# A change to a kernel

A Trainium2 kernel in raw Bass. Each change is traced through the code before it is run; then its result is given, and at the end why.

## The kernel

This version passes the check below. Parts that the changes do not touch are left out, as marked.

~~~python
from contextlib import ExitStack
import concourse.bass as bass
from concourse import mybir
ALU = mybir.AluOpType
ACT = mybir.ActivationFunctionType
AX = mybir.AxisListType
F32 = mybir.dt.float32
F32R = mybir.dt.float32r
I32 = mybir.dt.int32
U32 = mybir.dt.uint32
P = 128
EPS = 1e-5
NONE, SR, TSR, NR, EMPTY = range(5)
ROUTES = 4
def build_cond_mlp(nc, x, cond, w1_nr, b1_nr, w2_nr, b2_nr, w1_tsr, b1_tsr, w2_tsr, b2_tsr,
                   w1_sr, b1_sr, w2_sr, b2_sr, w3_sr, b3_sr, gamma, beta, out):
    B, T, H = x.shape
    KT = H // P
    HT = w1_sr.shape[1] // P
    PER = 512 // T
    TT = PER * T // P
    ROWS = P // PER
    SLOTS = B // PER + ROUTES - 1
    MIN_GROUPS = B // PER
    NROWS = B * ROWS
    POOL_TT = TT - 1
    assert KT == 2 and HT == 4 and TT * ROWS == T and TT == 4 and B % PER == 0
    with ExitStack() as ctx:
        def sb(name, shape, dt=F32):
            return ctx.enter_context(nc.sbuf_tensor(name, shape, dt))
        def sem(name):
            return ctx.enter_context(nc.semaphore(name))
# ... lines 33 to 48 left out
        gamma_b = sb("gamma_b", [P, H])
        beta_b = sb("beta_b", [P, H])
# ... lines 51 to 58 left out
        before = sb("before", [B, ROUTES])
# ... lines 60 to 62 left out
        over = sb("over", [B, ROUTES, PER])
        over_before = sb("over_before", [B, ROUTES, PER])
        base = sb("base", [B, 1])
        rank_of = sb("rank_of", [B, ROUTES])
        rank = sb("rank", [B, 1])
        full = sb("full", [B, PER])
        passed = sb("passed", [B, PER])
        nth = sb("nth", [B, 1])
        in_place = sb("in_place", [B, 1])
        slot_id = sb("slot_id", [B, SLOTS])
        in_slot = sb("in_slot", [B, SLOTS])
        row_place = sb("row_place", [B, P])
        row_val = sb("row_val", [B, P])
        row_at = sb("row_at", [B, P])
        load_idx = sb("load_idx", [P, SLOTS], I32)
        store_idx = sb("store_idx", [P, SLOTS], I32)
        groups = sb("groups", [1, ROUTES])
        zeros = sb("zeros", [1, ROUTES])
        ends = sb("ends", [1, ROUTES])
        ended = sb("ended", [1, SLOTS, ROUTES])
        cls_f = sb("cls_f", [1, SLOTS])
        cls_tab = sb("cls_tab", [1, SLOTS], I32)
        xs = [sb(f"xs{s}", [P, TT, H]) for s in range(SLOTS)]
# ... lines 86 to 97 left out
        def psum(name, banks):
            return ctx.enter_context(nc.psum_tensor(name, [P, banks, 512], F32))
        ps_x = psum("ps_x", KT)
        ps_a = [psum(f"ps_a{m}", 1) for m in range(2)]
        ps_b = psum("ps_b", 1)
        ps_f = psum("ps_f", 2)
        ps_z = psum("ps_z", 1)
# ... lines 105 to 109 left out
        consts = sem("consts")
        pool_step = sem("pool_step")
        zeroed = sem("zeroed")
        dve_step = sem("dve_step")
        own_done = sem("own_done")
        counts_ps = sem("counts_ps")
        place_done = sem("place_done")
        rows_ps = sem("rows_ps")
        load_idx_done = sem("load_idx_done")
        store_idx_done = sem("store_idx_done")
        tab_done = sem("tab_done")
        rows_t = sem("rows_t")
        bias_done = sem("bias_done")
# ... lines 123 to 129 left out
        x_loaded = [sem(f"x_loaded{s}") for s in range(SLOTS)]
# ... lines 131 to 143 left out
        rstd_done = sem("rstd_done")
        z_done = sem("z_done")
        gam_pool, gam_dve = sem("gam_pool"), sem("gam_dve")
        o_pool, o_dve = sem("o_pool"), sem("o_dve")
        stored = [sem(f"stored{s}") for s in range(SLOTS)]
        CONSTS = 10
        WARM = 10
        EARLY = 3
        HID = 6
        SHORT, SHORT_STEP = (4, 6), (4, 2)
        def w_part(raw, src, hi, lo):
            return raw, src.rearrange("(k p) n -> p k n", p=P), hi, lo
        def w1_part(lo, hi, src):
            return w_part(w1_raw[:, :, lo:hi], src, w1_hi[:, :, lo:hi], w1_lo[:, :, lo:hi])
        def wf_part(n, route, src):
            cols = slice(route * KT * H, (route + 1) * KT * H)
            return w_part(wf_raw[:, n], src, wf_hi[:, cols].rearrange("p (k n) -> p k n", k=KT),
                          wf_lo[:, cols].rearrange("p (k n) -> p k n", k=KT))
        W_L1 = [w1_part(0, 512, w1_sr), w_part(w2_raw[:, :, :], w2_sr, w2_hi[:, :, :], w2_lo[:, :, :]),
                w1_part(512, 768, w1_tsr), w1_part(768, 1024, w1_nr)]
        W_F = [wf_part(0, SR, w3_sr), wf_part(1, TSR, w2_tsr), wf_part(2, NR, w2_nr)]
        L1_COL = {SR: 0, TSR: 512, NR: 768}
        L1_WAIT = {SR: 1, TSR: 3, NR: 4}
        def upto_x(g):
            return g + 2
        counts_pt = ps_a[0][0:B, 0, 0:ROUTES]
        ranks_pt = ps_a[0][0:B, 0, ROUTES:2 * ROUTES]
        rows_pt = ps_b[:, 0, 0:SLOTS]
        bias_pt = ps_a[1][:, 0, 0:16]
        block = ctx.enter_context(nc.Block())
        def spread(row, tiles):
            return row[:, :].rearrange("p (a h) -> p a h", a=1).broadcast_to([P, tiles, H])
        def load_classes(eng, name):
            regs = [eng.alloc_register(f"{name}{s}") for s in range(SLOTS)]
            eng.load(regs, cls_tab[0:1, 0:SLOTS])
            return [eng.snap(r, min_val=0, max_val=EMPTY) for r in regs]
        def each_step(eng, cls, step, finish):
            for s in range(SLOTS + 1):
                if s < MIN_GROUPS:
                    step(s)
                elif s < SLOTS:
                    with eng.If(cls[s] > NR):
                        if s == MIN_GROUPS:
                            finish(s - 1)
                        else:
                            with eng.If(cls[s - 1] < EMPTY):
                                finish(s - 1)
                            with eng.Else():
                                pass
                    with eng.Else():
                        step(s)
                else:
                    with eng.If(cls[s - 1] < EMPTY):
                        finish(s - 1)
                    with eng.Else():
                        pass
        def if_next(eng, cls, s, part):
            if s + 1 < MIN_GROUPS:
                part(s + 1)
            elif s + 1 < SLOTS:
                with eng.If(cls[s + 1] < EMPTY):
                    part(s + 1)
                with eng.Else():
                    pass
        @block.sync
        def _(sp):
            sp.dma_start(cond_col[:, :], cond.rearrange("(b a) -> b a", a=1)).then_inc(cond_in, 16)
            for i in (0, 1):
                sp.dma_start(W_L1[i][0], W_L1[i][1]).then_inc(w_in[i], 16)
            sp.dma_start(W_F[0][0], W_F[0][1]).then_inc(w_in[4], 16)
            sp.wait_ge(zeroed, 2)
            for r, b in ((SR, b3_sr), (TSR, b2_tsr), (NR, b2_nr)):
                sp.dma_start(bf_raw[:, r * H:(r + 1) * H], b.rearrange("(a n) -> a n", a=1).broadcast_to([2, H])
                             ).then_inc(bf_in, 16)
            for dst, b in ((gamma_b, gamma), (beta_b, beta)):
                sp.dma_start(dst[:, :], b.rearrange("(a n) -> a n", a=1).broadcast_to([P, H])
                             ).then_inc(bcast_in, 16)
            sp.wait_ge(x_loaded[0], 16)
            for i in (2, 3):
                sp.dma_start(W_L1[i][0], W_L1[i][1]).then_inc(w_in[i], 16)
            for i in (1, 2):
                sp.dma_start(W_F[i][0], W_F[i][1]).then_inc(w_in[4 + i], 16)
            sp.wait_ge(tab_done, 1)
            cls = load_classes(sp, "sp_cls")
            for s in range(MIN_GROUPS - 1):
                sp.wait_ge(stored[s], 16)
            for s in reversed(range(MIN_GROUPS, SLOTS)):
                with sp.If(cls[s] < EMPTY):
                    sp.wait_ge(stored[s], 16)
                with sp.Else():
                    pass
            sp.wait_ge(stored[MIN_GROUPS - 1], 16)
        @block.gpsimd
        def _(pool):
            nc.gpsimd.iota(route_id[:, :], [[-1, ROUTES]], base=NR, channel_multiplier=0,
                           allow_small_or_imprecise_dtypes=True).then_inc(consts, 1)
            nc.gpsimd.memset(ones_b[:, :], 1.0).then_inc(consts, 1)
            nc.gpsimd.memset(tri[:, :], 1.0).then_inc(pool_step, 1)
            nc.gpsimd.memset(bias_rows[:, :], 0.0).then_inc(zeroed, 1)
            pool.wait_ge(pool_step, 1)
            nc.gpsimd.affine_select(out=tri[:, :], in_=tri[:, :], compare_op=ALU.is_ge, fill=0.0,
                                    base=-1, pattern=[[1, B]], channel_multiplier=-1).then_inc(consts, 1)
            nc.gpsimd.iota(steps_of[:, :, :], [[0, ROUTES], [PER, PER]], base=0, channel_multiplier=0,
                           allow_small_or_imprecise_dtypes=True).then_inc(consts, 1)
            nc.gpsimd.iota(full[:, :], [[PER, PER]], base=PER, channel_multiplier=0,
                           allow_small_or_imprecise_dtypes=True).then_inc(consts, 1)
            nc.gpsimd.iota(slot_id[:, :], [[1, SLOTS]], base=0, channel_multiplier=0,
                           allow_small_or_imprecise_dtypes=True).then_inc(consts, 1)
            nc.gpsimd.iota(row_place[:, :], [[1, PER], [0, ROWS]], base=0, channel_multiplier=0,
                           allow_small_or_imprecise_dtypes=True).then_inc(consts, 1)
            nc.gpsimd.iota(row_val[:, :], [[0, PER], [1, ROWS]], base=-NROWS, channel_multiplier=ROWS,
                           allow_small_or_imprecise_dtypes=True).then_inc(consts, 1)
            nc.gpsimd.iota(minus_row[:, :], [[0, 1]], base=0, channel_multiplier=-1,
                           allow_small_or_imprecise_dtypes=True).then_inc(consts, 1)
            nc.gpsimd.memset(ident[:, :], 0.0).then_inc(pool_step, 1)
            pool.wait_ge(pool_step, 2)
            nc.gpsimd.affine_select(out=ident[:, :], in_=ident[:, :], compare_op=ALU.not_equal, fill=1.0,
                                    base=0, pattern=[[-1, P]], channel_multiplier=1).then_inc(consts, 1)
            nc.gpsimd.memset(bf_raw[:, :], 0.0).then_inc(zeroed, 1)
            nc.gpsimd.memset(half[:, :], -0.5).then_inc(pool_step, 1)
            x_rows = x.rearrange("b (q t) h -> (b q) (t h)", t=TT)
            out_rows = out.rearrange("b (q t) h -> (b q) (t h)", t=TT)
            def gather(s):
                nc.gpsimd.indirect_dma_start(
                    out=xs[s][:, :, :].rearrange("p t h -> p (t h)"), out_offset=None, in_=x_rows,
                    in_offset=bass.IndirectOffsetOnAxis(ap=load_idx[:, s:s + 1], axis=0)
                ).then_inc(x_loaded[s], 16)
            pool.wait_ge(load_idx_done, 1)
            for s in range(EARLY):
                gather(s)
            none = slice(NONE * KT * H, (NONE + 1) * KT * H)
            for w in (wf_hi, wf_lo):
                nc.gpsimd.memset(w[:, none].bitcast(F32), 0.0).then_inc(wf_lo_done, 1)
            for i, (raw, _, hi, lo) in enumerate(W_F):
                pool.wait_ge(wf_hi_done, i + 1)
                nc.gpsimd.tensor_tensor(lo.rearrange("p k n -> p (k n)"), raw.rearrange("p k n -> p (k n)"),
                                        hi.bitcast(F32).rearrange("p k n -> p (k n)"), ALU.subtract
                                        ).then_inc(wf_lo_done, 1)
            for s in range(EARLY, SLOTS):
                gather(s)
            pool.wait_ge(bcast_in, 16 * 2)
            nc.gpsimd.tensor_scalar(gamma_b[:, :], gamma_b[:, :], float(H) ** 0.5, None, ALU.mult
                                    ).then_inc(gamma_done, 1)
            pool.wait_ge(gamma_done, 1)
            pool.wait_ge(pool_step, 3)
            pool.wait_ge(tab_done, 1)
            cls = load_classes(pool, "pool_cls")
            last_row = pool.alloc_register("last_row")
            pool.reg_mov(last_row, NROWS - 1)
            def root(g):
                pool.wait_ge(mv_done, g + 1)
                nc.gpsimd.tensor_tensor(rstd[:, g, :], hvar[:, g, :], half[:, :], ALU.pow).then_inc(rstd_step, 1)
            def shifted(g):
                pool.wait_ge(rstd_step, g + 1)
                nc.gpsimd.tensor_tensor(shift[:, g, :], rstd[:, g, :], neg_mean[:, g, :], ALU.mult
                                        ).then_inc(rstd_done, 1)
            def times_gamma(g, n):
                tiles = xs[g][:, 0:n, :]
                pool.wait_ge(z_done, TT * g + (TT if n == POOL_TT else n))
                nc.gpsimd.tensor_tensor(tiles, tiles, spread(gamma_b, n), ALU.mult).then_inc(gam_pool, 1)
            def plus_beta(g, n):
                tiles = xs[g][:, 0:n, :]
                pool.wait_ge(gam_pool, g + 1)
                nc.gpsimd.tensor_tensor(tiles, tiles, spread(beta_b, n), ALU.add).then_inc(o_pool, 1)
            def scatter(g, last):
                if g == 0:
                    pool.wait_ge(store_idx_done, 1)
                if not last:
                    pool.wait_ge(o_pool, g + 1)
                pool.wait_ge(o_dve, 2 * (g + 1))
                nc.gpsimd.indirect_dma_start(
                    out=out_rows, out_offset=bass.IndirectOffsetOnAxis(ap=store_idx[:, g:g + 1], axis=0),
                    in_=xs[g][:, :, :].rearrange("p t h -> p (t h)"), in_offset=None,
                    bounds_check=last_row, oob_is_err=False).then_inc(stored[g], 16)
            def pool_group(g):
                if g > 0:
                    times_gamma(g - 1, POOL_TT)
                root(g)
                shifted(g)
                if g > 0:
                    plus_beta(g - 1, POOL_TT)
                    scatter(g - 1, False)
            def pool_step_of(s):
                if s > 0:
                    pool_group(s - 1)
            def pool_finish(g):
                times_gamma(g - 1, 2)
                root(g)
                plus_beta(g - 1, 2)
                scatter(g - 1, False)
                scatter(g, True)
            each_step(pool, cls, pool_step_of, pool_finish)
        @block.scalar
        def _(act):
            act.wait_ge(zeroed, 1)
            for row, b in ((4 * SR, b1_sr), (4 * TSR, b1_tsr), (4 * NR, b1_nr), (14, b2_sr)):
                n = b.shape[0] // P
                act.dma_start(bias_rows[row:row + n, :], b.rearrange("(m p) -> m p", p=P)).then_inc(rows_in, 16)
            act.wait_ge(consts, CONSTS)
            nc.scalar.activation(warm[:, :], ident[0:1, 0:1], ACT.Gelu)
            def w_high(i):
                act.wait_ge(w_in[i], 16)
                nc.scalar.activation(W_L1[i][2], W_L1[i][0], ACT.Copy).then_inc(w_hi_done, 1)
            def wf_high(i):
                act.wait_ge(w_in[4 + i], 16)
                nc.scalar.activation(W_F[i][2], W_F[i][0], ACT.Copy).then_inc(wf_hi_done, 1)
            def other_routes():
                for i in (2, 3):
                    w_high(i)
                for i in (1, 2):
                    wf_high(i)
            def x_high(g):
                act.wait_ge(xT_ready, upto_x(g))
                nc.scalar.activation(x_hi[g % 2][:, :, :], ps_x[:, :, :], ACT.Copy).then_inc(x_hi_done, 1)
            def gelu(bank, hi, bias, nth, count):
                act.wait_ge(mm_ready, nth)
                nc.scalar.activation(hi, bank, ACT.Gelu, bias=bias)
                nc.scalar.activation(bank, bank, ACT.Gelu, bias=bias).then_inc(gelu_done, count)
            def z(g, t, dst):
                nc.scalar.activation(dst, xs[g][:, t, :], ACT.Identity, bias=shift[:, g, t:t + 1],
                                     scale=rstd[:, g, t:t + 1]).then_inc(z_done, 1)
            def normed(g):
                act.wait_ge(rstd_done, g + 1)
                if g > 0:
                    act.wait_ge(o_dve, 2 * g)
                z(g, TT - 1, ps_z[:, 0, 0:H])
                for t in range(TT - 1):
                    z(g, t, xs[g][:, t, :])
            def normed_second(g):
                act.wait_ge(rstd_done, g + 1)
                for t in range(TT):
                    z(g, t, xs[g][:, t, :] if t < 2 else ps_a[0][:, 0, (t - 2) * H:(t - 1) * H])
            w_high(0)
            w_high(1)
            wf_high(0)
            act.wait_ge(bf_in, 16 * 3)
            nc.scalar.activation(bf_round[:, :], bf_raw[:, :], ACT.Copy).then_inc(bf_rounded, 1)
            for kt in range(KT):
                act.wait_ge(xT_ready, kt + 1)
                nc.scalar.activation(x_hi[0][:, kt, :], ps_x[:, kt, :], ACT.Copy).then_inc(x_hi_done, 1)
            act.wait_ge(bias_done, 1)
            act.wait_ge(tab_done, 1)
            cls = load_classes(act, "act_cls")
            def act_step(s):
                f = f_hi[s % 2]
                if s > 0:
# ... lines 390 to 404 left out
                with act.Else():
# ... lines 406 to 412 left out
                            x_high(1)
                    if s >= 2:
                        normed(s - 2)
            each_step(act, cls, act_step, lambda g: normed_second(g - 1))
        @block.vector
        def _(dve):
            step = [0]
            def chain(ins):
                step[0] += 1
                ins.then_inc(dve_step, 1)
                dve.wait_ge(dve_step, step[0])
            nc.vector.memset(zeros[:, :], 0.0)
            nc.vector.memset(bf_parts[:, :].bitcast(F32), 0.0)
# ... lines 426 to 428 left out
            chain(nc.vector.tensor_scalar(key[:, :], cond_col[:, :].bitcast(U32), float(NR), None, ALU.min))
            dve.wait_ge(consts, CONSTS)
            nc.vector.tensor_scalar(own[:, :], route_id[:, :], key[:, 0:1], None, ALU.is_equal
                                    ).then_inc(own_done, 1)
            nc.vector.tensor_scalar(before[:, :], route_id[:, :], key[:, 0:1], None, ALU.is_gt)
            dve.wait_ge(own_done, 1)
            dve.wait_ge(counts_ps, 1)
            nc.vector.tensor_tensor(rank_of[:, :], ranks_pt, own[:, :], ALU.mult).then_inc(dve_step, 1)
            nc.vector.tensor_tensor(
                over[:, :, :], counts_pt.rearrange("b (r a) -> b r a", a=1).broadcast_to([B, ROUTES, PER]),
                steps_of[:, :, :], ALU.is_gt).then_inc(dve_step, 1)
            step[0] += 2
            dve.wait_ge(dve_step, step[0] - 1)
            nc.vector.tensor_reduce(rank[:, :], rank_of[:, :], AX.X, ALU.add).then_inc(dve_step, 1)
            dve.wait_ge(dve_step, step[0])
            nc.vector.tensor_tensor(
                over_before[:, :, :], over[:, :, :],
                before[:, :].rearrange("b (r a) -> b r a", a=1).broadcast_to([B, ROUTES, PER]), ALU.mult
            ).then_inc(dve_step, 1)
            step[0] += 2
            dve.wait_ge(dve_step, step[0] - 1)
            nc.vector.tensor_scalar(passed[:, :], full[:, :], rank[:, 0:1], None, ALU.is_le).then_inc(dve_step, 1)
            dve.wait_ge(dve_step, step[0])
            nc.vector.tensor_reduce(base[:, :], over_before[:, :, :], AX.XY, ALU.add).then_inc(dve_step, 1)
            step[0] += 2
            dve.wait_ge(dve_step, step[0] - 1)
            chain(nc.vector.tensor_reduce(nth[:, :], passed[:, :], AX.X, ALU.add))
            chain(nc.vector.scalar_tensor_tensor(out=in_place[:, :], in0=nth[:, :], scalar=-float(PER),
                                                 in1=rank[:, :], op0=ALU.mult, op1=ALU.add))
            nc.vector.tensor_scalar(in_slot[:, :], slot_id[:, :], base[:, 0:1], nth[:, 0:1],
                                    ALU.subtract, ALU.is_equal).then_inc(place_done, 1)
            nc.vector.scalar_tensor_tensor(out=row_at[:, :], in0=row_place[:, :], scalar=in_place[:, 0:1],
                                           in1=row_val[:, :], op0=ALU.is_equal, op1=ALU.mult
                                           ).then_inc(place_done, 1)
            chain(nc.vector.tensor_reduce(groups[:, :], over[0:1, :, :], AX.X, ALU.add))
            chain(nc.vector.tensor_tensor_scan(ends[:, :], groups[:, :], zeros[:, :], 0.0, ALU.add, ALU.add))
            dve.wait_ge(rows_ps, 1)
            nc.vector.tensor_scalar(load_idx[:, :], rows_pt, float(NROWS), float(NROWS - 1), ALU.add, ALU.min
                                    ).then_inc(load_idx_done, 1)
            nc.vector.tensor_scalar(store_idx[:, :], rows_pt, float(NROWS), None, ALU.add
                                    ).then_inc(store_idx_done, 1)
            for r in range(ROUTES):
                nc.vector.tensor_scalar(ended[:, :, r], slot_id[0:1, :], ends[:, r:r + 1], None, ALU.is_ge
                                        ).then_inc(dve_step, 1)
            step[0] += ROUTES
            dve.wait_ge(dve_step, step[0])
            chain(nc.vector.tensor_reduce(cls_f[:, :], ended[:, :, :], AX.X, ALU.add))
            nc.vector.tensor_copy(cls_tab[:, :], cls_f[:, :]).then_inc(tab_done, 1)
            dve.wait_ge(rows_t, 1)
            nc.vector.tensor_copy(bias_cols[:, :], bias_pt).then_inc(bias_done, 1)
            def w_low(i):
                dve.wait_ge(w_hi_done, i + 1)
                nc.vector.tensor_tensor(W_L1[i][3], W_L1[i][0], W_L1[i][2].bitcast(F32), ALU.subtract
                                        ).then_inc(w_lo_done, 1)
            def x_low(g):
                dve.wait_ge(x_hi_done, upto_x(g))
                nc.vector.tensor_tensor(x_lo[g % 2][:, :, :], ps_x[:, :, :], x_hi[g % 2][:, :, :].bitcast(F32),
                                        ALU.subtract).then_inc(x_lo_done, 1)
            def low(bank, hi, lo, nth, count):
                dve.wait_ge(gelu_done, nth)
                nc.vector.tensor_tensor(lo, bank, hi.bitcast(F32), ALU.subtract).then_inc(low_done, count)
            def whole_y(g):
                dve.wait_ge(f_ready, 2 * g + 2)
                nc.vector.tensor_tensor(xs[g][:, :, :], ps_f[:, :, :].rearrange("p b (t h) -> p (b t) h", t=2),
                                        xs[g][:, :, :], ALU.add).then_inc(y_done, 1)
                dve.wait_ge(y_done, g + 1)
                for t in range(TT):
                    nc.vector.bn_stats(stats[:, t, :], xs[g][:, t, :]).then_inc(bn_done, 1)
            def last_y(g):
                for b in range(2):
                    tiles = ps_x[:, b, :].rearrange("p (t h) -> p t h", t=2)
                    dve.wait_ge(f_ready, 2 * g + b + 1)
                    nc.vector.tensor_tensor(tiles, tiles, xs[g][:, 2 * b:2 * b + 2, :], ALU.add).then_inc(y_last, 1)
                    dve.wait_ge(y_last, b + 1)
                    for t in range(2):
                        nc.vector.bn_stats(stats[:, 2 * b + t, :], ps_x[:, b, t * H:(t + 1) * H]
                                           ).then_inc(bn_done, 1)
            def moments(g):
                mean_e, m2_e, mean_o, m2_o = (stats[:, :, c] for c in (1, 2, 4, 5))
                dve.wait_ge(bn_done, TT * g + TT)
                nc.vector.tensor_tensor(diff[:, :], mean_e, mean_o, ALU.subtract).then_inc(agg_step, 1)
                nc.vector.tensor_tensor(m2[:, :], m2_e, m2_o, ALU.add).then_inc(agg_step, 1)
                nc.vector.tensor_scalar(mean_h[:, :], mean_e, -0.5, None, ALU.mult).then_inc(agg_step, 1)
                dve.wait_ge(agg_step, 4 * g + 1)
                nc.vector.scalar_tensor_tensor(out=diff2[:, :], in0=diff[:, :], scalar=H / 4.0, in1=diff[:, :],
                                               op0=ALU.mult, op1=ALU.mult).then_inc(agg_step, 1)
                dve.wait_ge(agg_step, 4 * g + 3)
                nc.vector.scalar_tensor_tensor(out=neg_mean[:, g, :], in0=mean_o, scalar=-0.5, in1=mean_h[:, :],
                                               op0=ALU.mult, op1=ALU.add)
                dve.wait_ge(agg_step, 4 * g + 4)
                nc.vector.scalar_tensor_tensor(out=hvar[:, g, :], in0=m2[:, :], scalar=H * EPS, in1=diff2[:, :],
                                               op0=ALU.add, op1=ALU.add).then_inc(mv_done, 1)
            def gamma_beta(g, tiles, out_tiles, n):
                dve.wait_ge(z_done, TT * g + (1 if n == 1 else TT))
                nc.vector.tensor_tensor(tiles, tiles, spread(gamma_b, n), ALU.mult).then_inc(gam_dve, 1)
                dve.wait_ge(gam_dve, g + 1)
                nc.vector.tensor_tensor(out_tiles, tiles, spread(beta_b, n), ALU.add).then_inc(o_dve, 2)
            def gamma_beta_one(g):
                gamma_beta(g, ps_z[:, :, 0:H], xs[g][:, TT - 1:TT, :], 1)
            def gamma_beta_two(g):
                gamma_beta(g, ps_a[0][:, 0, :].rearrange("p (t h) -> p t h", t=2), xs[g][:, 2:TT, :], 2)
            def middle(g):
                whole_y(g)
                moments(g)
            def final(g):
                def tile(t):
                    return ps_x[:, t // 2, (t % 2) * H:(t % 2 + 1) * H]
                last_y(g)
                moments(g)
                dve.wait_ge(mv_done, g + 1)
                for t in range(TT):
                    nc.vector.scalar_tensor_tensor(out=tile(t), in0=tile(t), scalar=neg_mean[:, g, t:t + 1],
                                                   in1=gamma_b[:, :], op0=ALU.add, op1=ALU.mult).then_inc(u_last, 1)
                gamma_beta_two(g - 1)
                dve.wait_ge(rstd_step, g + 1)
                for t in range(TT):
                    dve.wait_ge(u_last, t + 1)
                    ins = nc.vector.scalar_tensor_tensor(out=xs[g][:, t, :], in0=tile(t),
                                                         scalar=rstd[:, g, t:t + 1], in1=beta_b[:, :],
                                                         op0=ALU.mult, op1=ALU.add)
                ins.then_inc(o_dve, 2)
            w_low(0)
            dve.wait_ge(bf_rounded, 1)
# ... lines 552 to 554 left out
            for kt in range(KT):
                dve.wait_ge(x_hi_done, kt + 1)
                nc.vector.tensor_tensor(x_lo[0][:, kt, :], ps_x[:, kt, :], x_hi[0][:, kt, :].bitcast(F32),
                                        ALU.subtract).then_inc(x_lo_done, 1)
            w_low(1)
            dve.wait_ge(tab_done, 1)
            cls = load_classes(dve, "dve_cls")
            def norm_part(s):
                if s >= 1:
                    middle(s - 1)
                if s == 2:
                    dve.wait_ge(gamma_done, 1)
                if s >= 2:
                    gamma_beta_one(s - 2)
# ... lines 569 to 595 left out
        def _(pe):
            pe.wait_ge(consts, CONSTS)
            pe.wait_ge(own_done, 1)
            nc.tensor.matmul(counts_pt, ones_b[:, :], own[:, :], start=True, stop=True)
            nc.tensor.matmul(ranks_pt, tri[:, :], own[:, :], start=True, stop=True).then_inc(counts_ps, 1)
            pe.wait_ge(place_done, 2)
            nc.tensor.matmul(rows_pt, row_at[:, :], in_slot[:, :], start=True, stop=True).then_inc(rows_ps, 1)
            pe.wait_ge(rows_in, 16 * 4)
            nc.tensor.transpose(bias_pt, bias_rows[:, :], ident[0:16, 0:16]).then_inc(rows_t, 1)
            def transpose_x(g):
                pe.wait_ge(x_loaded[g], 16)
                for kt in range(KT):
                    for t in range(TT):
                        mm = nc.tensor.transpose(ps_x[:, kt, t * P:(t + 1) * P],
                                                 xs[g][:, t, kt * P:(kt + 1) * P], ident[:, :])
                    if g == 0 or kt == KT - 1:
                        mm.then_inc(xT_ready, 1)
            def next_x(g):
                pe.wait_ge(x_lo_done, upto_x(g))
                transpose_x(g + 1)
            def layer1(route, m, g, bank, count):
                cols = slice(L1_COL[route] + m * P, L1_COL[route] + (m + 1) * P)
                xh, xl, dst = x_hi[g % 2], x_lo[g % 2], bank[:, 0, :]
                for kt in range(KT):
                    if g == 0:
                        pe.wait_ge(x_lo_done, kt + 1)
                    nc.tensor.matmul(dst, w1_lo[:, kt, cols], xh[:, kt, :], start=(kt == 0), stop=False)
                    nc.tensor.matmul(dst, w1_hi[:, kt, cols], xl[:, kt, :], start=False, stop=False)
                    mm = nc.tensor.matmul(dst, w1_hi[:, kt, cols], xh[:, kt, :], start=False, stop=(kt == KT - 1))
                mm.then_inc(mm_ready, count)
            def long_first(g):
# ... lines 627 to 632 left out
                else:
                    pe.wait_ge(low_done, HID * (g - 1) + 5)
                layer1(SR, 1, g, ps_a[1], 1)
                if g > 0:
                    pe.wait_ge(low_done, HID * (g - 1) + 6)
                else:
                    pe.wait_ge(store_idx_done, 1)
                layer1(SR, 2, g, ps_b, 1)
                pe.wait_ge(low_done, HID * g + 1)
                layer1(SR, 3, g, ps_a[0], 1)
            def short_first(route, g):
                pe.wait_ge(w_lo_done, L1_WAIT[route])
                for m in range(2):
                    if g > 0:
                        pe.wait_ge(low_done, HID * (g - 1) + SHORT[m])
                    layer1(route, m, g, ps_a[m], SHORT_STEP[m])
                    if g == 0 and m == 0:
                        next_x(0)
# ... lines 651 to 712 left out
INPUTS = ["x", "itok_B_0_2"] + ["L0_cond_" + n for n in (
    "w1_nr", "b1_nr", "w2_nr", "b2_nr", "w1_tsr", "b1_tsr", "w2_tsr", "b2_tsr",
    "w1_sr", "b1_sr", "w2_sr", "b2_sr", "w3_sr", "b3_sr", "gamma", "beta")]
def kernel(**inputs):
# ... lines 717 to 721 left out
    for name in INPUTS:
        a = np.ascontiguousarray(inputs[name])
        arrays[f"{name}_dram"] = a
        args.append(nc.dram_tensor(f"{name}_dram", a.shape, mybir.dt.from_np(a.dtype), kind="ExternalInput").ap())
    args.append(nc.dram_tensor("out_dram", inputs["x"].shape, F32, kind="ExternalOutput").ap())
# ... lines 727 to 730 left out
~~~

## The check

Each version is built for the chip and then run in the instruction-level simulator with its race detector on. The run must end, and the outputs must be finite and agree with the reference within bounds. A version can fail by a data race, a semaphore race, a deadlock, NaN or inf, wrong values, a read of memory that it has not written, or a refusal by the build. The simulator fills memory that was never written with NaN and refuses most reads of bytes that still belong to an earlier tile.

## Change 1, to the kernel above

~~~diff
--- before.py
+++ after.py
@@ -22,7 +22,7 @@
     ROWS = P // PER
     SLOTS = B // PER + ROUTES - 1
     MIN_GROUPS = B // PER
-    NROWS = B * ROWS
+    PLACES = SLOTS * PER
     POOL_TT = TT - 1
     assert KT == 2 and HT == 4 and TT * ROWS == T and TT == 4 and B % PER == 0
     with ExitStack() as ctx:
@@ -65,17 +65,12 @@
         base = sb("base", [B, 1])
         rank_of = sb("rank_of", [B, ROUTES])
         rank = sb("rank", [B, 1])
-        full = sb("full", [B, PER])
-        passed = sb("passed", [B, PER])
-        nth = sb("nth", [B, 1])
-        in_place = sb("in_place", [B, 1])
         slot_id = sb("slot_id", [B, SLOTS])
-        in_slot = sb("in_slot", [B, SLOTS])
-        row_place = sb("row_place", [B, P])
-        row_val = sb("row_val", [B, P])
-        row_at = sb("row_at", [B, P])
-        load_idx = sb("load_idx", [P, SLOTS], I32)
-        store_idx = sb("store_idx", [P, SLOTS], I32)
+        place_id = sb("place_id", [B, PLACES])
+        seq_ones = sb("seq_ones", [B, 2])
+        place = sb("place", [B, 1])
+        at_place = sb("at_place", [B, PLACES])
+        place_tab = sb("place_tab", [1, 2, PLACES], I32)
         groups = sb("groups", [1, ROUTES])
         zeros = sb("zeros", [1, ROUTES])
         ends = sb("ends", [1, ROUTES])
@@ -113,10 +108,9 @@
         dve_step = sem("dve_step")
         own_done = sem("own_done")
         counts_ps = sem("counts_ps")
-        place_done = sem("place_done")
-        rows_ps = sem("rows_ps")
-        load_idx_done = sem("load_idx_done")
-        store_idx_done = sem("store_idx_done")
+        at_place_done = sem("at_place_done")
+        places_ps = sem("places_ps")
+        place_tab_done = sem("place_tab_done")
         tab_done = sem("tab_done")
         rows_t = sem("rows_t")
         bias_done = sem("bias_done")
@@ -168,8 +162,8 @@
             return g + 2
         counts_pt = ps_a[0][0:B, 0, 0:ROUTES]
         ranks_pt = ps_a[0][0:B, 0, ROUTES:2 * ROUTES]
-        rows_pt = ps_b[:, 0, 0:SLOTS]
         bias_pt = ps_a[1][:, 0, 0:16]
+        places_pt = ps_z[0:1, 0, 0:2 * PLACES].rearrange("p (a n) -> p a n", a=2)
         block = ctx.enter_context(nc.Block())
         def spread(row, tiles):
             return row[:, :].rearrange("p (a h) -> p a h", a=1).broadcast_to([P, tiles, H])
@@ -177,6 +171,15 @@
             regs = [eng.alloc_register(f"{name}{s}") for s in range(SLOTS)]
             eng.load(regs, cls_tab[0:1, 0:SLOTS])
             return [eng.snap(r, min_val=0, max_val=EMPTY) for r in regs]
+        def load_places(eng, regs, row, s, first, n, hi):
+            eng.load(regs[0:n], place_tab[0:1, row, s * PER + first:s * PER + first + n])
+            return [eng.snap(r, min_val=0, max_val=hi) for r in regs[0:n]]
+        def x_of(seq):
+            return x[bass.ds(seq, 1), :, :].rearrange("a (q t) h -> (a q) t h", t=TT)
+        def out_of(seq):
+            return out[bass.ds(seq, 1), :, :].rearrange("a (q t) h -> (a q) t h", t=TT)
+        def rows_of(s, j):
+            return xs[s][j * ROWS:(j + 1) * ROWS, :, :]
         def each_step(eng, cls, step, finish):
             for s in range(SLOTS + 1):
                 if s < MIN_GROUPS:
@@ -218,21 +221,44 @@
             for dst, b in ((gamma_b, gamma), (beta_b, beta)):
                 sp.dma_start(dst[:, :], b.rearrange("(a n) -> a n", a=1).broadcast_to([P, H])
                              ).then_inc(bcast_in, 16)
-            sp.wait_ge(x_loaded[0], 16)
+            seq_regs = [sp.alloc_register(f"sp_seq{j}") for j in range(PER)]
+            taken_regs = [sp.alloc_register(f"sp_taken{j}") for j in range(PER)]
+            def fetch(s, n):
+                seqs = load_places(sp, seq_regs, 0, s, 0, n, B - 1)
+                for j in range(n):
+                    sp.dma_start(rows_of(s, j), x_of(seqs[j])).then_inc(x_loaded[s], 16)
+            sp.wait_ge(place_tab_done, 1)
+            fetch(0, PER // 2)
+            for s in range(1, EARLY):
+                fetch(s, PER)
             for i in (2, 3):
                 sp.dma_start(W_L1[i][0], W_L1[i][1]).then_inc(w_in[i], 16)
             for i in (1, 2):
                 sp.dma_start(W_F[i][0], W_F[i][1]).then_inc(w_in[4 + i], 16)
+            for s in range(EARLY, SLOTS):
+                fetch(s, PER)
             sp.wait_ge(tab_done, 1)
             cls = load_classes(sp, "sp_cls")
+            def store(g, n):
+                taken = load_places(sp, taken_regs, 1, g, 0, n, 1)
+                seqs = load_places(sp, seq_regs, 0, g, 0, n, B - 1)
+                if n == PER:
+                    sp.wait_ge(o_pool, g + 1)
+                sp.wait_ge(o_dve, 2 * (g + 1))
+                for j in range(n):
+                    sp.dma_start(out_of(seqs[j]), rows_of(g, j), cond=(taken[j] > 0)).then_inc(stored[g], 16)
+            def sp_step(s):
+                if s > 0:
+                    store(s - 1, PER)
+            each_step(sp, cls, sp_step, lambda g: store(g, PER // 2))
             for s in range(MIN_GROUPS - 1):
-                sp.wait_ge(stored[s], 16)
+                sp.wait_ge(stored[s], 16 * PER)
             for s in reversed(range(MIN_GROUPS, SLOTS)):
                 with sp.If(cls[s] < EMPTY):
-                    sp.wait_ge(stored[s], 16)
+                    sp.wait_ge(stored[s], 16 * PER)
                 with sp.Else():
                     pass
-            sp.wait_ge(stored[MIN_GROUPS - 1], 16)
+            sp.wait_ge(stored[MIN_GROUPS - 1], 16 * PER)
         @block.gpsimd
         def _(pool):
             nc.gpsimd.iota(route_id[:, :], [[-1, ROUTES]], base=NR, channel_multiplier=0,
@@ -245,14 +271,13 @@
                                     base=-1, pattern=[[1, B]], channel_multiplier=-1).then_inc(consts, 1)
             nc.gpsimd.iota(steps_of[:, :, :], [[0, ROUTES], [PER, PER]], base=0, channel_multiplier=0,
                            allow_small_or_imprecise_dtypes=True).then_inc(consts, 1)
-            nc.gpsimd.iota(full[:, :], [[PER, PER]], base=PER, channel_multiplier=0,
-                           allow_small_or_imprecise_dtypes=True).then_inc(consts, 1)
             nc.gpsimd.iota(slot_id[:, :], [[1, SLOTS]], base=0, channel_multiplier=0,
                            allow_small_or_imprecise_dtypes=True).then_inc(consts, 1)
-            nc.gpsimd.iota(row_place[:, :], [[1, PER], [0, ROWS]], base=0, channel_multiplier=0,
+            nc.gpsimd.iota(place_id[:, :], [[1, PLACES]], base=0, channel_multiplier=0,
                            allow_small_or_imprecise_dtypes=True).then_inc(consts, 1)
-            nc.gpsimd.iota(row_val[:, :], [[0, PER], [1, ROWS]], base=-NROWS, channel_multiplier=ROWS,
+            nc.gpsimd.iota(seq_ones[:, 0:1], [[0, 1]], base=0, channel_multiplier=1,
                            allow_small_or_imprecise_dtypes=True).then_inc(consts, 1)
+            nc.gpsimd.memset(seq_ones[:, 1:2], 1.0).then_inc(consts, 1)
             nc.gpsimd.iota(minus_row[:, :], [[0, 1]], base=0, channel_multiplier=-1,
                            allow_small_or_imprecise_dtypes=True).then_inc(consts, 1)
             nc.gpsimd.memset(ident[:, :], 0.0).then_inc(pool_step, 1)
@@ -261,16 +286,6 @@
                                     base=0, pattern=[[-1, P]], channel_multiplier=1).then_inc(consts, 1)
             nc.gpsimd.memset(bf_raw[:, :], 0.0).then_inc(zeroed, 1)
             nc.gpsimd.memset(half[:, :], -0.5).then_inc(pool_step, 1)
-            x_rows = x.rearrange("b (q t) h -> (b q) (t h)", t=TT)
-            out_rows = out.rearrange("b (q t) h -> (b q) (t h)", t=TT)
-            def gather(s):
-                nc.gpsimd.indirect_dma_start(
-                    out=xs[s][:, :, :].rearrange("p t h -> p (t h)"), out_offset=None, in_=x_rows,
-                    in_offset=bass.IndirectOffsetOnAxis(ap=load_idx[:, s:s + 1], axis=0)
-                ).then_inc(x_loaded[s], 16)
-            pool.wait_ge(load_idx_done, 1)
-            for s in range(EARLY):
-                gather(s)
             none = slice(NONE * KT * H, (NONE + 1) * KT * H)
             for w in (wf_hi, wf_lo):
                 nc.gpsimd.memset(w[:, none].bitcast(F32), 0.0).then_inc(wf_lo_done, 1)
@@ -279,8 +294,6 @@
                 nc.gpsimd.tensor_tensor(lo.rearrange("p k n -> p (k n)"), raw.rearrange("p k n -> p (k n)"),
                                         hi.bitcast(F32).rearrange("p k n -> p (k n)"), ALU.subtract
                                         ).then_inc(wf_lo_done, 1)
-            for s in range(EARLY, SLOTS):
-                gather(s)
             pool.wait_ge(bcast_in, 16 * 2)
             nc.gpsimd.tensor_scalar(gamma_b[:, :], gamma_b[:, :], float(H) ** 0.5, None, ALU.mult
                                     ).then_inc(gamma_done, 1)
@@ -288,8 +301,6 @@
             pool.wait_ge(pool_step, 3)
             pool.wait_ge(tab_done, 1)
             cls = load_classes(pool, "pool_cls")
-            last_row = pool.alloc_register("last_row")
-            pool.reg_mov(last_row, NROWS - 1)
             def root(g):
                 pool.wait_ge(mv_done, g + 1)
                 nc.gpsimd.tensor_tensor(rstd[:, g, :], hvar[:, g, :], half[:, :], ALU.pow).then_inc(rstd_step, 1)
@@ -305,16 +316,6 @@
                 tiles = xs[g][:, 0:n, :]
                 pool.wait_ge(gam_pool, g + 1)
                 nc.gpsimd.tensor_tensor(tiles, tiles, spread(beta_b, n), ALU.add).then_inc(o_pool, 1)
-            def scatter(g, last):
-                if g == 0:
-                    pool.wait_ge(store_idx_done, 1)
-                if not last:
-                    pool.wait_ge(o_pool, g + 1)
-                pool.wait_ge(o_dve, 2 * (g + 1))
-                nc.gpsimd.indirect_dma_start(
-                    out=out_rows, out_offset=bass.IndirectOffsetOnAxis(ap=store_idx[:, g:g + 1], axis=0),
-                    in_=xs[g][:, :, :].rearrange("p t h -> p (t h)"), in_offset=None,
-                    bounds_check=last_row, oob_is_err=False).then_inc(stored[g], 16)
             def pool_group(g):
                 if g > 0:
                     times_gamma(g - 1, POOL_TT)
@@ -322,16 +323,13 @@
                 shifted(g)
                 if g > 0:
                     plus_beta(g - 1, POOL_TT)
-                    scatter(g - 1, False)
             def pool_step_of(s):
                 if s > 0:
                     pool_group(s - 1)
             def pool_finish(g):
-                times_gamma(g - 1, 2)
+                times_gamma(g - 1, POOL_TT)
                 root(g)
-                plus_beta(g - 1, 2)
-                scatter(g - 1, False)
-                scatter(g, True)
+                plus_beta(g - 1, POOL_TT)
             each_step(pool, cls, pool_step_of, pool_finish)
         @block.scalar
         def _(act):
@@ -369,11 +367,12 @@
                 z(g, TT - 1, ps_z[:, 0, 0:H])
                 for t in range(TT - 1):
                     z(g, t, xs[g][:, t, :])
-            def normed_second(g):
-                act.wait_ge(rstd_done, g + 1)
-                for t in range(TT):
-                    z(g, t, xs[g][:, t, :] if t < 2 else ps_a[0][:, 0, (t - 2) * H:(t - 1) * H])
+            seq_regs = [act.alloc_register(f"act_seq{j}") for j in range(PER // 2)]
+            taken_regs = [act.alloc_register(f"act_taken{j}") for j in range(PER // 2)]
             w_high(0)
+            act.wait_ge(place_tab_done, 1)
+            for j, seq in enumerate(load_places(act, seq_regs, 0, 0, PER // 2, PER // 2, B - 1)):
+                act.dma_start(rows_of(0, PER // 2 + j), x_of(seq)).then_inc(x_loaded[0], 16)
             w_high(1)
             wf_high(0)
             act.wait_ge(bf_in, 16 * 3)
@@ -413,7 +412,15 @@
                             x_high(1)
                     if s >= 2:
                         normed(s - 2)
-            each_step(act, cls, act_step, lambda g: normed_second(g - 1))
+            def act_finish(g):
+                normed(g - 1)
+                n = PER // 2
+                taken = load_places(act, taken_regs, 1, g, n, n, 1)
+                seqs = load_places(act, seq_regs, 0, g, n, n, B - 1)
+                act.wait_ge(o_dve, 2 * (g + 1))
+                for j in range(n):
+                    act.dma_start(out_of(seqs[j]), rows_of(g, n + j), cond=(taken[j] > 0)).then_inc(stored[g], 16)
+            each_step(act, cls, act_step, act_finish)
         @block.vector
         def _(dve):
             step = [0]
@@ -447,26 +454,15 @@
             ).then_inc(dve_step, 1)
             step[0] += 2
             dve.wait_ge(dve_step, step[0] - 1)
-            nc.vector.tensor_scalar(passed[:, :], full[:, :], rank[:, 0:1], None, ALU.is_le).then_inc(dve_step, 1)
-            dve.wait_ge(dve_step, step[0])
-            nc.vector.tensor_reduce(base[:, :], over_before[:, :, :], AX.XY, ALU.add).then_inc(dve_step, 1)
-            step[0] += 2
-            dve.wait_ge(dve_step, step[0] - 1)
-            chain(nc.vector.tensor_reduce(nth[:, :], passed[:, :], AX.X, ALU.add))
-            chain(nc.vector.scalar_tensor_tensor(out=in_place[:, :], in0=nth[:, :], scalar=-float(PER),
-                                                 in1=rank[:, :], op0=ALU.mult, op1=ALU.add))
-            nc.vector.tensor_scalar(in_slot[:, :], slot_id[:, :], base[:, 0:1], nth[:, 0:1],
-                                    ALU.subtract, ALU.is_equal).then_inc(place_done, 1)
-            nc.vector.scalar_tensor_tensor(out=row_at[:, :], in0=row_place[:, :], scalar=in_place[:, 0:1],
-                                           in1=row_val[:, :], op0=ALU.is_equal, op1=ALU.mult
-                                           ).then_inc(place_done, 1)
+            chain(nc.vector.tensor_reduce(base[:, :], over_before[:, :, :], AX.XY, ALU.add))
+            chain(nc.vector.scalar_tensor_tensor(out=place[:, :], in0=base[:, :], scalar=float(PER), in1=rank[:, :],
+                                                 op0=ALU.mult, op1=ALU.add))
+            nc.vector.tensor_scalar(at_place[:, :], place_id[:, :], place[:, 0:1], None, ALU.is_equal
+                                    ).then_inc(at_place_done, 1)
             chain(nc.vector.tensor_reduce(groups[:, :], over[0:1, :, :], AX.X, ALU.add))
             chain(nc.vector.tensor_tensor_scan(ends[:, :], groups[:, :], zeros[:, :], 0.0, ALU.add, ALU.add))
-            dve.wait_ge(rows_ps, 1)
-            nc.vector.tensor_scalar(load_idx[:, :], rows_pt, float(NROWS), float(NROWS - 1), ALU.add, ALU.min
-                                    ).then_inc(load_idx_done, 1)
-            nc.vector.tensor_scalar(store_idx[:, :], rows_pt, float(NROWS), None, ALU.add
-                                    ).then_inc(store_idx_done, 1)
+            dve.wait_ge(places_ps, 1)
+            nc.vector.tensor_copy(place_tab[:, :, :], places_pt).then_inc(place_tab_done, 1)
             for r in range(ROUTES):
                 nc.vector.tensor_scalar(ended[:, :, r], slot_id[0:1, :], ends[:, r:r + 1], None, ALU.is_ge
                                         ).then_inc(dve_step, 1)
@@ -518,15 +514,12 @@
                 dve.wait_ge(agg_step, 4 * g + 4)
                 nc.vector.scalar_tensor_tensor(out=hvar[:, g, :], in0=m2[:, :], scalar=H * EPS, in1=diff2[:, :],
                                                op0=ALU.add, op1=ALU.add).then_inc(mv_done, 1)
-            def gamma_beta(g, tiles, out_tiles, n):
-                dve.wait_ge(z_done, TT * g + (1 if n == 1 else TT))
-                nc.vector.tensor_tensor(tiles, tiles, spread(gamma_b, n), ALU.mult).then_inc(gam_dve, 1)
+            def gamma_beta_one(g):
+                dve.wait_ge(z_done, TT * g + 1)
+                nc.vector.tensor_tensor(ps_z[:, 0, 0:H], ps_z[:, 0, 0:H], gamma_b[:, :], ALU.mult).then_inc(gam_dve, 1)
                 dve.wait_ge(gam_dve, g + 1)
-                nc.vector.tensor_tensor(out_tiles, tiles, spread(beta_b, n), ALU.add).then_inc(o_dve, 2)
-            def gamma_beta_one(g):
-                gamma_beta(g, ps_z[:, :, 0:H], xs[g][:, TT - 1:TT, :], 1)
-            def gamma_beta_two(g):
-                gamma_beta(g, ps_a[0][:, 0, :].rearrange("p (t h) -> p t h", t=2), xs[g][:, 2:TT, :], 2)
+                nc.vector.tensor_tensor(xs[g][:, TT - 1, :], ps_z[:, 0, 0:H], beta_b[:, :], ALU.add
+                                        ).then_inc(o_dve, 2)
             def middle(g):
                 whole_y(g)
                 moments(g)
@@ -539,7 +532,7 @@
                 for t in range(TT):
                     nc.vector.scalar_tensor_tensor(out=tile(t), in0=tile(t), scalar=neg_mean[:, g, t:t + 1],
                                                    in1=gamma_b[:, :], op0=ALU.add, op1=ALU.mult).then_inc(u_last, 1)
-                gamma_beta_two(g - 1)
+                gamma_beta_one(g - 1)
                 dve.wait_ge(rstd_step, g + 1)
                 for t in range(TT):
                     dve.wait_ge(u_last, t + 1)
@@ -598,12 +591,14 @@
             pe.wait_ge(own_done, 1)
             nc.tensor.matmul(counts_pt, ones_b[:, :], own[:, :], start=True, stop=True)
             nc.tensor.matmul(ranks_pt, tri[:, :], own[:, :], start=True, stop=True).then_inc(counts_ps, 1)
-            pe.wait_ge(place_done, 2)
-            nc.tensor.matmul(rows_pt, row_at[:, :], in_slot[:, :], start=True, stop=True).then_inc(rows_ps, 1)
+            pe.wait_ge(at_place_done, 1)
+            nc.tensor.matmul(places_pt[:, 0, :], seq_ones[:, 0:1], at_place[:, :], start=True, stop=True)
+            nc.tensor.matmul(places_pt[:, 1, :], seq_ones[:, 1:2], at_place[:, :], start=True, stop=True
+                             ).then_inc(places_ps, 1)
             pe.wait_ge(rows_in, 16 * 4)
             nc.tensor.transpose(bias_pt, bias_rows[:, :], ident[0:16, 0:16]).then_inc(rows_t, 1)
             def transpose_x(g):
-                pe.wait_ge(x_loaded[g], 16)
+                pe.wait_ge(x_loaded[g], 16 * PER)
                 for kt in range(KT):
                     for t in range(TT):
                         mm = nc.tensor.transpose(ps_x[:, kt, t * P:(t + 1) * P],
@@ -635,8 +630,6 @@
                 layer1(SR, 1, g, ps_a[1], 1)
                 if g > 0:
                     pe.wait_ge(low_done, HID * (g - 1) + 6)
-                else:
-                    pe.wait_ge(store_idx_done, 1)
                 layer1(SR, 2, g, ps_b, 1)
                 pe.wait_ge(low_done, HID * g + 1)
                 layer1(SR, 3, g, ps_a[0], 1)
~~~

### Trace

1. Hunks in order.
   - `NROWS` goes and `PLACES = SLOTS * PER` comes.
   - The index buffers go. `place_id`, `seq_ones`, `place`, `at_place` and `place_tab` come.
   - Semaphores `at_place_done`, `places_ps` and `place_tab_done` replace four others.
   - `rows_pt` (bank `ps_b`) becomes `places_pt` in `ps_z`.
   - New helpers are `load_places`, `x_of`, `out_of` and `rows_of`.
   - SP gains `fetch`, `store` and `each_step`, with final waits of `16 * PER`.
   - Pool loses iotas, `gather` and `scatter`. Its finish now handles three tiles.
   - ACT loads half of slot 0 and stores half of the last group.
   - DVE's placement chain is shortened, and `gamma_beta` becomes `gamma_beta_one`.
   - PE gets two place matmuls, a wait of `16 * PER` on `x_loaded`, and loses a `store_idx_done` wait.

2. Placement arithmetic. Formerly slot = base + nth and position = rank - PER*nth. The new `place` = base*PER + rank is the same number. With PER = 4, base 2 and rank 5 it gives 13, which is slot 3, position 1, and the old form gives 3 and 5-4 = 1. For each place column `at_place` has at most one 1. Row 0 is the sequence number and row 1 is 1 if taken. Empty places yield 0 and 0, within `max_val`.

3. `CONSTS = 10`. After the change the increments are: route_id, ones_b, tri, steps_of, slot_id, place_id, seq_ones column 0, seq_ones column 1, minus_row, ident. That is ten, so `wait_ge(consts, CONSTS)` in PE and DVE covers every new constant.

4. DVE chain by numbers. Let c be `step[0]` after the `key` chain.
   - `rank_of` brings c+1 and `over` brings c+2. `step[0] += 2` makes it c+2, and the wait is for c+1.
   - `rank` reduces `rank_of` and brings c+3. The wait `dve_step, step[0]` is for c+2, so `over` is complete.
   - `over_before` is written with `.then_inc(dve_step, 1)`, which brings c+4. `step[0] += 2` makes c+4.
   - `dve.wait_ge(dve_step, step[0] - 1)` waits for c+3, meaning `rank` is complete.
   - Next comes `chain(nc.vector.tensor_reduce(base[:, :], over_before[:, :, :], AX.XY, ALU.add))`.

5. Question: does anything order that reduction after the write of `over_before`? The writer's completion is the step from c+3 to c+4. The only wait between them is for c+3. `chain` issues its instruction first and waits for c+5 afterwards, so its wait protects `place` and not the read of `over_before`. The two instructions are neighbours on the Vector queue, with no third instruction between them.

6. In the version before, the `passed` instruction stood here. It read only `full` and `rank`, for which c+3 was enough. After it, `dve.wait_ge(dve_step, step[0])` waited for c+4, and only then did the reduction read `over_before`. The diff removes `passed` together with that wait, while the `- 1` wait stays.

7. Does queue order suffice? The Trainium skill's page "VectorE: DVE Perf Modes" says it does not: the drain after an operation does not make a same-engine read after write safe. Without a semaphore the tail of a tile just written was read stale. Here the bytes are all B*ROUTES*PER floats per the tile's shape, and the last ones written are exposed. The overlap is exact: same buffer, same partitions. No other semaphore, such as `own_done` or `counts_ps`, is touched in between. The question of step 5 is followed to an unordered access.

8. Later steps of this chain. `place` reads `base` after c+5 and `rank` after c+3: ordered. `at_place` follows the wait for c+6: ordered. PE waits `at_place_done` 1. `groups` reads `over`, complete since c+2. `place_tab` is written after `places_ps` 1. These hold.

9. Place matmuls. Contraction is over B partitions and the output is one partition with PLACES columns each. `seq_ones[:, 0:1]` against `at_place` is fp32. The second `start=True` clears written-bits of the same bank, not data, and neither group accumulates further. `2 * PLACES` must fit 512, whose size depends on B, not printed; no conclusion is drawn from it.

10. Bank `ps_z`. DVE reads it for `place_tab`. The next writer is `z(g, TT - 1, ps_z...)` after `rstd_done` 1, which rests on `mv_done`, produced by DVE long after its copy. Closed by `act.wait_ge(rstd_done, g + 1)`.

11. PE's removed `store_idx_done` guarded `ps_b` against `rows_pt`. `rows_pt` is gone, so `ps_b` has no earlier reader at g = 0. `counts_pt` and `ranks_pt` in `ps_a[0]` are read before `at_place_done`, which PE waits for.

12. Loads. Slot 0 gets PER//2 DMAs from SP and PER//2 from ACT, 16 each, and others PER from SP. PE waits for the full total `16 * PER`, so no intermediate value is used.

13. Finish path at group g. `pool_finish` waits `z_done` TT*(g-1)+TT, which `normed(g - 1)` supplies, then `o_pool` reaches g. SP's steps stored up to g-1, waiting `o_pool` g. `store(g, PER // 2)` waits `o_dve` 2(g+1), given by `final`, which writes all four tiles on DVE. ACT stores places n to 2n-1 under the same wait. The totals of `stored[g]` reach `16 * PER` if a DMA whose `cond` is false still increments; the Trainium skill does not say.

14. DVE `final(g)`: `gamma_beta_one(g - 1)` waits `z_done` TT*(g-1)+1, the `ps_z` tile written first, and gives `o_dve` 2g. Pool covers tiles 0 to 2 of `xs[g - 1]` and DVE tile 3, disjoint.

15. Left-out parts (`act_step`, `dve_step_of`, `last_layer`, `long_second`, `pe_step`, `kernel`) are not needed for the finding, since both accesses and every wait between them are printed.

16. Ranking. The `over_before` read has one count too few on its wait and occurs in the prologue of every run, before any x load or store, so it precedes any doubt about conditional DMAs. The forecast is a data race reported on `over_before` between the multiply and the `base` reduction.

Verdict before the run: it fails with a data race (chance of passing: 5 in 100).

### Result

The version failed with a data race.

~~~text
RaceCondition: Single-core race (core 0)
READ(over_before) without proper synchronization with prior op WRITE(over_before) which is DVE instruction #11, but this READ is only synchronized with DVE instructions through #10.
Prior Instruction I-3889 : DVE TensorTensor wait:S[dve_step]>=3 out=[dt.float32@over_before_set:[[32, 64], [1, 32]]] in=[dt.float32@over_set:[[32, 64], [1, 32]], dt.float32@before_set:[[4, 64], [1, 4], [0, 8]]] op=AluOpType.mult  update:S[dve_step]++1
Current Instruction I-3891 : DVE TensorReduce wait:S[dve_step]>=4 out=[dt.float32@base_set:[[1, 64], [1, 1]]] in=[dt.float32@over_before_set:[[32, 64], [8, 4], [1, 8]]] op=AluOpType.add axis=AxisListType.XY  update:S[dve_step]++1
~~~

## Trying a fix

Step 5 found it. I-3889 is the `over_before` multiply, DVE #11; I-3891 is the `base` reduction. The message's `>=3` gives c = 1, so the reduction's `>=4` is c+3, while the multiply brings `dve_step` to 5, c+4. The reduction's wait must count it.

~~~diff
--- before.py
+++ after.py
@@ -454,5 +454,5 @@
             ).then_inc(dve_step, 1)
             step[0] += 2
-            dve.wait_ge(dve_step, step[0] - 1)
+            dve.wait_ge(dve_step, step[0])
             chain(nc.vector.tensor_reduce(base[:, :], over_before[:, :, :], AX.XY, ALU.add))
             chain(nc.vector.scalar_tensor_tensor(out=place[:, :], in0=base[:, :], scalar=float(PER), in1=rank[:, :],
~~~

The wait becomes `dve_step` at least 5, which the multiply itself supplies, and it includes `rank` at 4. No count changes and the increment is already issued, so no deadlock arises from it. The remaining risk is a fault hidden behind this one: the conditional stores must still give `stored[g]` its `16 * PER`, and the register-addressed DMAs and the new finish path have not yet been reached by a run. Chance of passing: 85 in 100.

The patched version passed the check.

The run confirms that waiting for the multiply's own completion closes the race, and that no other fault hidden behind it fails the check; it does not show a chip's behaviour, since the patched version was not run on one. The patch cures the fault. It gives up no overlap that would be safe, because the `base` reduction needs the multiply's result, and it keeps the whole of the change.

## Why change 1 failed

A reader must be ordered after its producer's completion; on this counter that means a wait for at least the count that the producer brings. The wait inside `chain` follows its instruction and cannot cover that instruction's read.

Before the change, `passed` stood after the short wait and needed only `rank`; the full wait behind it protected `base`.

A chip would be exposed too: the Trainium skill's page "VectorE: DVE Perf Modes" states that the drain does not make a same-engine read after write safe. No DVE operation intervenes here. How many elements would be stale is not run.

The trace in hindsight. The forecast was right, and steps 4 to 6 decided it. Step 9's open size closes: the message's `[0, 8]` shows PER = 8 and its `[32, 64]` shows B = 64, so SLOTS is 8 + 3 = 11, PLACES is 88, and `2 * PLACES` is 176, below 512. Step 13's doubt about a store whose `cond` is false is settled for the simulator only if the drawn inputs, which are not printed, leave a place of a stored group empty: the patched version keeps those stores and final waits and passes. On a chip it is not run. Step 15 set left-out lines aside and the finding did not rest on them.

To carry over. When an instruction is removed from a Vector chain that counts completions, recompute for the next reader which instruction its remaining wait covers. A `step[0] - 1` wait that suited the removed instruction may leave out the result that the new neighbour reads.
